# A change to a kernel

A Trainium2 kernel in raw Bass. Each change is traced through the code before it is run; then its result is given, and at the end why.

## The inputs

From the reference program:

~~~python
kernel_name = 'mk_seq_postln_d1_jaxref_r4_ce2c85'
~~~

The reference program's inputs, by name, type and shape:

~~~text
L0_attn_x: float32 [1, 4096, 256]
L0_attn_W_in: float32 [1024, 256]
L0_attn_W_conv: float32 [512, 1, 4]
L0_attn_b_conv: float32 [512]
L0_attn_W_dt: float32 [512, 512]
L0_attn_b_dt: float32 [512]
L0_attn_W_B: float32 [16, 512]
L0_attn_W_C: float32 [16, 512]
L0_attn_A_log: float32 [512, 16]
L0_attn_W_out: float32 [256, 512]
L0_ffn_router_weight: float32 [32, 256]
L0_ffn_e_score_bias: float32 [32]
L0_ffn_gate_up_proj: float32 [32, 256, 256]
L0_ffn_down_proj: float32 [32, 256, 128]
L0_ffn_shared_gate_w: float32 [256, 256]
L0_ffn_shared_up_w: float32 [256, 256]
L0_ffn_shared_down_w: float32 [256, 256]
~~~

## The kernel

This version passes the check below. Parts that the changes do not touch are left out, as marked.

~~~python
from contextlib import ExitStack
import concourse.bass as bass
from concourse import mybir
F32 = mybir.dt.float32
BF16 = mybir.dt.bfloat16
I32 = mybir.dt.int32
U32 = mybir.dt.uint32
ALU = mybir.AluOpType
ACT = mybir.ActivationFunctionType
AX = mybir.AxisListType
P = 128
D = 256
DI = 512
NST = 16
TAPS = 4
L = 4096
CH = 512
NCH = L // CH
KD = D // P
KI = DI // P
TS = CH // P
NT = L // P
E = 32
EI = 128
TOPK = 6
LN_EPS = 1e-5
NEVER, ZAPPED = -3.0e38, -3.2e38
NORM_MIN = 1e-12
CAP = L + P
NTILE = (L * TOPK) // P + E - 1 + 1
BC = 2 * NST
SW = 2 * NST
MH = KI // 2
HD = DI // 2
PE_STEPS = {
    0: [("RX", 0), ("RX", 1)], 1: [("IN", 0), ("IN", 1)], 2: [("IN", 2)], 3: [("IN", 3)],
    4: [("LG", 1), ("Z", 0)], 6: [("Z", 1)], 7: [("Z", 2)], 8: [("Z", 3)],
    9: [("RK", 0)], 10: [("GT", 0), ("GT", 1)],
    11: [("GT", 2), ("GT", 3), ("BC", 0)], 13: [("DT", 0)], 15: [("DT", 1)], 17: [("DT", 2)], 19: [("DT", 3)],
    21: [("OUT", 0)], 23: [("OUT", 1)],
}
LONG = {"BC", "DT"}
AHEAD = {"IN", "BC", "DT"}
BEHIND = {"GT", "OUT"}
LATE = {"RX", "LG", "RK", "PROB", "CHOOSE", "PLACE", "SCATTER"}
ACT_STEPS = {
    1: [("RX", 0), ("RX", 1)], 2: [("IN", 0)], 3: [("IN", 1)], 4: [("IN", 2)], 5: [("IN", 3)],
    6: [("PROB", 0), ("Z", 0)], 7: [("Z", 1)], 8: [("Z", 2)], 9: [("Z", 3), ("TANH", 0)],
    10: [("TANH", 1), ("TANH", 2)], 11: [("TANH", 3), ("GT", 0)], 12: [("GT", 1), ("GT", 2)], 13: [("GT", 3)],
    14: [("BC", 0)], 16: [("DT", 0)], 17: [("ABS", 0)], 18: [("DT", 1), ("EXP", 0)], 19: [("ABS", 1)],
    20: [("DT", 2), ("EXP", 1)], 21: [("ABS", 2)], 22: [("DT", 3), ("EXP", 2)], 23: [("ABS", 3)],
    24: [("EXP", 3)], 25: [("LN", 0)], 26: [("LN", 1)], 27: [("LN", 2)], 28: [("LN", 3)],
}
VE_STEPS = {
    1: [("GATE", 1)], 5: [("LG", 1)],
    6: [("CONV", 0), ("CONV", 1)], 7: [("Z", 0), ("CONV", 2), ("CONV", 3)], 8: [("CHOOSE", 0), ("Z", 1)],
    9: [("Z", 2)], 10: [("PLACE", 0), ("Z", 3)], 11: [("SILU", 0), ("SILU", 1)], 12: [("SILU", 2), ("SILU", 3)],
    15: [("BC", 0)], 17: [("GATE", 0)], 24: [("OUT", 0)], 26: [("OUT", 1), ("STATS", 0)],
    27: [("SOFT", 0)], 28: [("SOFT", 1)], 29: [("SOFT", 2)], 30: [("SOFT", 3), ("NORM", 0)],
}
AFTER = BEHIND | LATE | {"STATS", "NORM", "RSTD"}
POOL_STEPS = {s: [("SCATTER", k) for k in range((s - 11) * TS * TOPK // 21, (s - 10) * TS * TOPK // 21)]
              for s in range(11, SW)}
POOL_STEPS[SW - 3] += [("RSTD", 0)]
AGAIN = 100
MOVED = ("OUT", "STATS", "NORM", "RSTD")
def last_steps(steps, more):
    kept = {s: [u for u in of if u[0] not in MOVED] for s, of in steps.items()}
    return {s: kept.get(s, []) + more.get(s, []) for s in range(SW)}
LAST = {id(steps): last_steps(steps, more) for steps, more in (
    (PE_STEPS, {14: [("OUT", 0)], 15: [("OUT", 1)], 20: [("RX", AGAIN), ("RX", AGAIN + 1)], 22: [("LG", AGAIN + 1)],
                26: [("RK", AGAIN)]}),
    (ACT_STEPS, {21: [("RX", AGAIN), ("RX", AGAIN + 1)], 24: [("PROB", AGAIN)]}),
    (VE_STEPS, {16: [("OUT", 0)], 17: [("OUT", 1), ("STATS", 0)], 19: [("NORM", 0)], 23: [("LG", AGAIN + 1)],
                25: [("CHOOSE", AGAIN)], 27: [("PLACE", AGAIN)]}),
    (POOL_STEPS, {18: [("RSTD", 0)]}),
)}
AHEAD_TOO = AHEAD | {"TANH", "ABS", "EXP", "LN", "CONV", "SILU", "SOFT"}
BEHIND_TOO = BEHIND | {"STATS", "NORM", "RSTD"}
PROLOGUE = [("IN", m) for m in range(KI)] + [("BC", 0)] + [("DT", m) for m in range(KI)]
EPILOGUE = ([("GT", m) for m in range(KI)] + [("OUT", 0), ("OUT", 1)] + [("RX", 0), ("RX", 1), ("LG", 1), ("RK", 0)]
            + [("TOTAL", 1)])
def bank(use):
    return (use[1] + (use[0] == "DT")) % 2
def tasks(steps, s, ahead, behind, late):
    if not ahead:
        steps = LAST[id(steps)]
    return [u for u in steps.get(s, []) if (ahead or u[0] not in AHEAD_TOO) and (behind or u[0] not in BEHIND_TOO)
            and (late or u[0] not in LATE)]
def chunk_of(u, c, par):
    if u[0] in AHEAD_TOO:
        return c + 1, 1 - par
    if u[0] in BEHIND_TOO or (u[0] in LATE and u[1] >= AGAIN):
        return c - 1, 1 - par
    if u[0] in LATE:
        return c - 2, par
    return c, par
def body_uses(b, when):
    return [u for s in range(SW) for u in tasks(PE_STEPS, s, *when) if bank(u) == b]
def px_base(b, c):
    base = len([u for u in PROLOGUE if bank(u) == b])
    if isinstance(c, int) and c < 2:
        return base + (len(body_uses(b, (True, False, False))) if c else 0)
    return (base + len(body_uses(b, (True, False, False))) + len(body_uses(b, (True, True, False)))
            + (c - 2) * len(body_uses(b, (True, True, True))))
def use_no(u, c, when):
    b = bank(u)
    if isinstance(c, str) and c == "prologue":
        return [v for v in PROLOGUE if bank(v) == b].index(u)
    if isinstance(c, str) and c == "epilogue":
        before = px_base(b, NCH - 1) + len(body_uses(b, (False, True, True)))
        return before + [v for v in EPILOGUE if bank(v) == b].index(u)
    return px_base(b, c) + body_uses(b, when).index(u)
def transposes_of(u, c, when):
    if u[0] == "OUT":
        return [use_no(("GT", KI - 2 + v), c, when) for v in (0, 1)]
    if u[0] == "LG":
        return [use_no(("RX", u[1] - 1 + v), c, when) for v in (0, 1)]
    return None
def wait(eng, sem, value):
    if isinstance(value, int) and value <= 0:
        return
    eng.wait_ge(sem, value)
def chunks(eng, body):
    body(0, 0, (True, False, False))
    body(1, 1, (True, True, False))
    with eng.Fori(1, (NCH - 2) // 2) as i:
        body(2 * i, 0, (True, True, True))
        body(2 * i + 1, 1, (True, True, True))
    body(NCH - 2, 0, (True, True, True))
    body(NCH - 1, 1, (False, True, True))
class AfterScan:
    def __init__(self, nc, ctx, A):
        def sb(name, shape, dt=F32):
            return ctx.enter_context(nc.sbuf_tensor(name, shape, dt))
        def sem(name):
            return ctx.enter_context(nc.semaphore(name))
# ... lines 138 to 150 left out
        self.bias = sb("bias", [P, E])
        self.region = sb("region", [P, E])
        self.tri_f = sb("tri_f", [P, P])
        self.tri = sb("tri", [P, P], BF16)
        self.ones = sb("ones", [P, P], BF16)
        self.prob = sb("prob", [P, NT, E])
        self.rank = sb("rank", [P, NT, E])
        self.mask = sb("mask", [P, NT, E], BF16)
        self.masks = sb("masks", [P, E], BF16)
        self.msum = sb("msum", [P, E])
        self.corr = sb("corr", [P, TS, E + 2])
        self.zap = sb("zap", [P, TS, E + 2])
        self.top = sb("top", [P, TS, 8])
        self.rs = sb("rs", [P, TS])
        self.rows_at = sb("rows_at", [P, 2, TS, TOPK], U32)
        self.px = ctx.enter_context(nc.psum_tensor("px", [P, 2, CH], F32))
        self.x1_d = nc.dram_tensor("x1_rows", (L, D), F32, kind="Internal").ap()
        self.rows_d = nc.dram_tensor("expert_rows", (E * CAP, D), F32, kind="Internal").ap()
        self.s_xr = sem("xr_landed")
        self.s_route = sem("routing_constants_landed")
        self.px_full = [sem(f"px_full{i}") for i in range(2)]
        self.px_free = [sem(f"px_free{i}") for i in range(2)]
        self.g_done = sem("g_done")
        self.ln_step = sem("ln_step")
        self.seen = sem("wait_seen")
        self.var_done = sem("var_done")
        self.rstd_done = sem("rstd_done")
# ... lines 178 to 182 left out
        self.route = sem("route_step")
# ... lines 184 to 186 left out
    def load_constants(self, sp, A):
        for dst, src in (
            (self.w_r[:], A["router_T"].rearrange("(k p) e -> p k e", p=P)),
            (self.bias[:], A["router_bias"].partition_broadcast(P)),
            (self.region[:], A["region1"].partition_broadcast(P)),
            (self.tri_f[:], A["before"]),
        ):
            sp.dma_start(dst, src).then_inc(self.s_route, 16)
    def store_rows(self, sp, o, par):
        sp.wait_ge(self.x1_done, TS * (o + 1))
        sp.dma_start(self.x1_d.rearrange("(j p) d -> p j d", p=P)[:, bass.ds(o * TS, TS), :],
                     self.x1[:, par]).then_inc(self.x1_stored, 16)
    def tensor_use(self, pe, u, q, qpar, i, before=None):
# ... lines 200 to 202 left out
        px = self.px
        if kind == "GT" and m == 0:
            pe.wait_ge(self.g_done, 2 * TS * (q + 1))
        if kind == "RX" and m == 0:
            pe.wait_ge(self.x1_done, TS * (q + 1))
        if kind == "OUT" and m == 0 or kind == "LG":
            for v in (0, 1):
                pe.wait_ge(self.px_free[v], before[v] + 1)
        if kind == "RK":
            pe.wait_ge(self.mask_done, q + 1)
        wait(pe, self.px_free[b], i)
        if kind in ("GT", "RX"):
            for t in range(TS):
                src = self.g[:, t, m * P:(m + 1) * P] if kind == "GT" else self.x1[:, qpar, t, m * P:(m + 1) * P]
                mm = pe.transpose(px[:, b, t * P:(t + 1) * P], src, self.ident[:])
        elif kind == "OUT":
            for t in range(2):
                ts = 2 * m + t
                for k in range(KI):
                    mm = pe.matmul(px[:, b, t * D:(t + 1) * D], self.gT[:, k, ts * P:(ts + 1) * P], self.w_out[:, k, :],
                                   start=(k == 0 and t == 0), stop=(k == KI - 1), skip_group_check=True)
        elif kind == "LG":
            pe.wait_ge(self.s_route, 16 * 4)
            for t in range(TS):
                for k in range(KD):
                    mm = pe.matmul(px[:, b, t * E:(t + 1) * E], self.x1T[:, k, t * P:(t + 1) * P], self.w_r[:, k, :],
                                   start=(k == 0 and t == 0), stop=(k == KD - 1), skip_group_check=True)
        elif kind == "RK":
            for t in range(TS):
                terms = [(self.ones, self.masks[:])]
                terms += [(self.ones, self.mask[:, bass.ds(q * TS + v, 1), :]) for v in range(t)]
                terms += [(self.tri, self.mask[:, bass.ds(q * TS + t, 1), :])]
                for n, (lhsT, rhs) in enumerate(terms):
                    mm = pe.matmul(px[:, b, t * E:(t + 1) * E], lhsT[:], rhs, start=(n == 0 and t == 0),
                                   stop=(n == len(terms) - 1), skip_group_check=True)
        else:
            pe.wait_ge(self.rows_ready, q + 1)
            mm = pe.matmul(px[:, b, 0:E], self.ones[:], self.masks[:], start=True, stop=True)
        mm.then_inc(self.px_full[b], 1)
    def scalar_task(self, act, u, q, i):
        kind, m = u
        m = m % AGAIN
        b = bank(u)
        if kind == "PROB":
            act.wait_ge(self.logits_read, q + 1)
            pr = self.prob[:, bass.ds(q * TS, TS), :]
            act.activation(pr, pr, ACT.Exp).then_inc(self.exp_done, 1)
            return
        act.wait_ge(self.px_full[b], i + 1)
        dst = self.gT[:, m, :] if kind == "GT" else self.x1T[:, m, :]
        act.activation(dst, self.px[:, b, :], ACT.Copy).then_inc(self.px_free[b], 1)
    def pool_task(self, pool, u, q, qpar):
        kind, m = u
        m = m % AGAIN
        if kind == "RSTD":
            pool.wait_ge(self.var_done, q + 1)
            pool.tensor_tensor(self.rstd[:], self.var[:], self.half_c[:], ALU.pow).then_inc(self.rstd_done, 1)
        else:
            if m == 0:
                pool.wait_ge(self.rows_ready, q + 1)
                pool.sem_inc(self.seen, 1)
            t, k = m // TOPK, m % TOPK
            pool.indirect_dma_start(self.rows_d, bass.IndirectOffsetOnAxis(self.rows_at[:, qpar, t, k:k + 1], 0),
                                    self.x1[:, qpar, t, :], None).then_inc(self.scattered[qpar], 16)
    ROUTE_STEPS = 15
    def vector_task(self, ve, u, q, qpar, i):
        kind, m = u
        m = m % AGAIN
        b = bank(u)
        x1, xr, mv, stats = self.x1, self.xr, self.mv, self.stats
        here = bass.ds(q * TS, TS)
        prob = self.prob[:, here, :]
        slots, zap, top, rs = self.corr[:, :, 0:E], self.zap[:, :, 0:E], self.top, self.rs
        px3 = self.px[:, b, 0:TS * E].rearrange("p (t e) -> p t e", e=E)
        def then(ins):
            self.n += 1
            ins.then_inc(self.route, 1)
            ve.wait_ge(self.route, self.ROUTE_STEPS * q + self.n)
            ve.sem_inc(self.seen, 1)
        def rows(a):
            return a.unsqueeze(2).to_broadcast([P, TS, E])
        def cols(a):
            return a.unsqueeze(1).to_broadcast([P, TS, E])
        if kind == "OUT":
            ve.wait_ge(self.px_full[b], i + 1)
            ve.wait_ge(self.s_xr, 16 * (q + 1))
            r = xr[:, 2 * m:2 * m + 2, :]
            ve.tensor_tensor(r, self.px[:, b, :].rearrange("p (t d) -> p t d", t=2), r,
                             ALU.add).then_inc(self.px_free[b], 1)
        elif kind == "STATS":
            for v in (0, 1):
                ve.wait_ge(self.px_free[bank(("OUT", v))], i[v] + 1)
            for t in range(TS):
                ve.bn_stats(stats[:, t, :], xr[:, t, :]).then_inc(self.ln_step, 1)
            ve.wait_ge(self.ln_step, 2 * TS * q + TS)
            ve.sem_inc(self.seen, 1)
            for t in range(TS):
                ve.bn_aggr(mv[:, t, :], stats[:, t, :]).then_inc(self.ln_step, 1)
            ve.wait_ge(self.ln_step, 2 * TS * (q + 1))
            ve.tensor_scalar(self.var[:], mv[:, :, 1], LN_EPS, None, ALU.add).then_inc(self.var_done, 1)
        elif kind == "NORM":
            ve.wait_ge(self.rstd_done, q + 1)
            if not (isinstance(q, int) and q < 2):
                ve.wait_ge(self.x1_stored, 16 * (q - 1))
                ve.wait_ge(self.scattered[qpar], (q - qpar) * (8 * TS * TOPK))
            for t in range(TS):
                ve.tensor_scalar(x1[:, qpar, t, :], xr[:, t, :], mv[:, t, 0:1], self.rstd[:, t:t + 1],
                                 ALU.subtract, ALU.mult).then_inc(self.x1_done, 1)
        elif kind == "LG":
            self.n = 0
            ve.wait_ge(self.px_full[b], i + 1)
            then(ve.tensor_reduce(rs[:], px3, AX.X, ALU.max))
            ins = ve.tensor_tensor(prob, px3, rows(rs[:]), ALU.subtract)
            ins.then_inc(self.px_free[b], 1)
            ve.wait_ge(self.px_free[b], i + 1)
            ve.sem_inc(self.logits_read, 1)
        elif kind == "CHOOSE":
            ve.wait_ge(self.exp_done, q + 1)
            ve.sem_inc(self.seen, 1)
            then(ve.tensor_reduce(rs[:], prob, AX.X, ALU.add))
            then(ve.reciprocal(rs[:], rs[:]))
            then(ve.tensor_tensor(prob, prob, rows(rs[:]), ALU.mult))
            then(ve.tensor_tensor(slots, prob, cols(self.bias[:]), ALU.add))
            for t in range(TS):
                last = ve.max(top[:, t, :], self.corr[:, t, 0:E])
            then(last)
            then(ve.memset(top[:, :, TOPK:], NEVER))
            for t in range(TS):
                last = ve.match_replace(self.zap[:, t, :], top[:, t, :], self.corr[:, t, :], ZAPPED)
            then(last)
            ve.tensor_tensor(self.mask[:, here, :], zap, slots, ALU.not_equal).then_inc(self.mask_done, 1)
        elif kind == "PLACE":
            rank, mask = self.rank[:, here, :], self.mask[:, here, :]
            ve.wait_ge(self.px_full[b], i + 1)
            ve.tensor_copy(rank, px3).then_inc(self.px_free[b], 1)
            then(ve.tensor_tensor(zap, px3, cols(self.region[:]), ALU.add))
            then(ve.tensor_tensor(slots, zap, mask, ALU.mult))
            for t in range(TS):
                last = ve.max(top[:, t, :], self.corr[:, t, 0:E])
            then(last)
            if not (isinstance(q, int) and q < 2):
                ve.wait_ge(self.scattered[qpar], (q - qpar) * (8 * TS * TOPK))
            then(ve.tensor_scalar(self.rows_at[:, qpar], top[:, :, 0:TOPK], -1.0, None, ALU.add))
            then(ve.tensor_reduce(self.msum[:], mask.rearrange("p t e -> p e t"), AX.X, ALU.add))
            then(ve.tensor_tensor(self.msum[:], self.msum[:], self.masks[:], ALU.add))
            then(ve.tensor_copy(self.masks[:], self.msum[:]))
            ve.sem_inc(self.rows_ready, 1)
            assert self.n == self.ROUTE_STEPS, self.n
    def vector_constants(self, ve):
        ve.memset(self.half_c[:], -0.5)
        ve.memset(self.ones[:], 1.0)
        ve.memset(self.masks[:], 0.0)
        ve.memset(self.corr[:, :, E:], NEVER)
        ve.wait_ge(self.s_route, 16 * 4)
        ve.tensor_copy(self.tri[:], self.tri_f[:])
def mamba(nc, A, after):
    with ExitStack() as ctx:
        def sb(name, shape, dt=F32):
            return ctx.enter_context(nc.sbuf_tensor(name, shape, dt))
        def sem(name):
            return ctx.enter_context(nc.semaphore(name))
        g, xr, ident, w_out = after.g, after.xr, after.ident, after.w_out
        px, px_full, px_free, g_done = after.px, after.px_full, after.px_free, after.g_done
        w_in = sb("w_in", [P, KD, 2 * DI])
        w_dt = sb("w_dt", [P, KI, DI])
        w_bc = sb("w_bc", [P, KI, 3 * BC])
        w_conv = sb("w_conv", [P, KI, TAPS])
        b_conv = sb("b_conv", [P, KI])
        b_dt = sb("b_dt", [P, KI])
        a_neg = sb("a_neg", [P, KI, NST])
        sel_f = sb("sel_f", [3 * BC, BC])
        sel = sb("sel", [3 * BC, BC], BF16)
        xT = sb("xT", [P, 2, KD, CH])
        xin = sb("xin", [P, KI, TAPS - 1 + CH])
        u_sb = sb("u", [P, KI, CH])
        scr = sb("scr", [P, KI, CH])
        vb = sb("vb", [P, KI, CH])
        dt = sb("dt", [P, 2, KI, CH])
        dtu = sb("dtu", [P, KI, CH])
        dbu = sb("dbu", [P, 2, MH, CH])
        h = sb("h", [P, 2, MH, CH])
# ... lines 384 to 387 left out
        brow = scr[0:NST, 1, :]
        bc3 = sb("bc3", [3 * BC, 2, CH], BF16)
        bcr = scr[0:3 * BC, 0, :]
        b_dram = nc.dram_tensor("b_rows", (2, NST, CH), F32, kind="Internal").ap()
        carry = sb("carry", [P, NST, KI])
        y_ps = ctx.enter_context(nc.psum_tensor("y_ps", [P, TS, HD], F32))
        da_ps = ctx.enter_context(nc.psum_tensor("da_ps", [P, 2, CH], F32))
        cb_ps = ctx.enter_context(nc.psum_tensor("cb_ps", [P, 2, CH], F32))
# ... lines 396 to 422 left out
        NW = 10
        @block.sync
        def _(sp):
# ... lines 426 to 442 left out
            def load_rows(o):
                wait(sp, after.x1_done, TS * o)
                sp.dma_start(xr[:], x_d[:, bass.ds(o * TS, TS), :]).then_inc(after.s_xr, 16)
            def spread_rows(q, qpar):
                sp.wait_ge(brow_done, q + 1)
                sp.dma_start(b_dram[qpar], brow[:]).then_inc(brow_stored, 16)
                sp.wait_ge(brow_stored, 16 * (q + 1))
                for n in range(NST):
                    wait(sp, dbu_done, SW * q - NST + n + 1)
                    sp.dma_start(bb[:, n, :], b_dram[qpar, n].partition_broadcast(P)).then_inc(bb_landed[n], 16)
            def load_xT(q, qpar):
                wait(sp, tanh_z, TS * (q - 1))
                sp.dma_start(xT[:, qpar], xT_d[:, :, bass.ds(q * CH, CH)]).then_inc(s_xT[qpar], 16)
            def body(c, par):
                if not (isinstance(c, int) and c < 2):
                    after.store_rows(sp, c - 2, par)
                if not (isinstance(c, int) and c == 0):
                    load_rows(c - 1)
                if not (isinstance(c, int) and c + 2 >= NCH):
                    load_xT(c + 2, par)
                spread_rows(c + 1, 1 - par)
# ... lines 464 to 476 left out
        def _(pe):
            def part(u, k0, k1, q, qpar, i):
                kind, m = u
                b = bank(u)
                out = px[:, b, :]
                last = k1 == (KD if kind in ("IN", "Z") else KI)
                if k0 == 0:
                    if kind == "IN" and m == 0:
                        pe.wait_ge(s_xT[qpar], (q - qpar) * 8 + 16)
                    if kind == "BC":
                        pe.wait_ge(u_done, KI * (q + 1))
                    wait(pe, px_free[b], i)
                for k in range(k0, k1):
                    if kind == "IN":
                        lhsT, rhs = w_in[:, k, m * P:(m + 1) * P], xT[:, qpar, k, :]
                    elif kind == "Z":
                        lhsT, rhs = xT[:, qpar, k, m * P:(m + 1) * P], w_in[:, k, DI:2 * DI]
                    elif kind == "BC":
                        lhsT, rhs, out = w_bc[:, k, :], u_sb[:, k, :], px[0:3 * BC, b, :]
                    else:
                        lhsT, rhs = w_dt[:, k, m * P:(m + 1) * P], u_sb[:, k, :]
# ... lines 498 to 500 left out
            def spread_c(c, s, par):
                n = s % NST
                if s == 0:
                    pe.wait_ge(bc_step, 3 * (c + 1))
                wait(pe, hc_done, SW * c + s - 1)
                pe.matmul(cb_ps[:, s % 2, :], sel[:, NST + n:NST + n + 1].to_broadcast([3 * BC, P]), bc3[:, par, :],
                          start=True, stop=True).then_inc(cb_full, 1)
            def sum_states(c, s):
                pe.wait_ge(hc_done, SW * c + s + 1)
                if s % NST == 0:
                    wait(pe, g_done, TS * (2 * c + s // NST))
                for t in range(TS):
                    for m in range(MH):
                        mm = pe.matmul(y_ps[:, t, m * P:(m + 1) * P], hc[:, s % 2, m, t * P:(t + 1) * P],
                                       ident[:], is_transpose=True, start=(s % NST == 0 and m == 0 and t % 2 == 0),
                                       stop=(s % NST == NST - 1 and m == MH - 1 and t % 2 == 1), skip_group_check=True)
                mm.then_inc(ytr_done, 1)
# ... lines 518 to 522 left out
            def body(c, par, when):
                ahead, behind, late = when
                for s in range(SW):
                    if s > 0:
                        sum_states(c, s - 1)
                    elif behind:
                        sum_states(c - 1, SW - 1)
                    if s + 1 < SW:
                        spread_c(c, s + 1, par)
                    elif ahead:
# ... lines 533 to 545 left out
            chunks(pe, body)
            sum_states(NCH - 1, SW - 1)
        @block.scalar
        def _(act):
            def task(u, q, qpar, i, before=None):
                kind, m = u
                b = bank(u)
                if kind in ("IN", "Z", "BC", "DT"):
                    act.wait_ge(px_full[b], i + 1)
                if kind == "IN":
                    if m == 0:
                        act.wait_ge(head_done, q + 1)
                    act.activation(xin[:, m, TAPS - 1:], px[:, b, :], ACT.Copy).then_inc(px_free[b], 1)
                elif kind == "TANH":
                    act.wait_ge(conv_step, KI * TAPS * q + KI * (TAPS - 1) + m + 1)
                    if before is not None:
                        act.wait_ge(px_free[bank(("Z", TS - 1))], before + 1)
                    act.activation(scr[:, m, :], u_sb[:, m, :], ACT.Tanh).then_inc(tanh_u, 1)
                elif kind == "BC":
                    wait(act, brow_stored, 16 * q)
                    act.activation(brow[:], px[0:NST, b, :], ACT.Copy).then_inc(brow_done, 1)
                    act.activation(bc3[:, qpar, :], px[0:3 * BC, b, :], ACT.Copy).then_inc(bc_hi, 1)
                elif kind == "DT":
                    wait(act, dt_done, KI * q)
                    act.activation(vb[:, m, :], px[:, b, :], ACT.Identity, bias=b_dt[:, m:m + 1]).then_inc(px_free[b], 1)
                elif kind == "ABS":
                    act.wait_ge(px_free[bank(("DT", m))], i + 1)
                    act.wait_ge(bc_step, 3 * (q + 1))
                    act.wait_ge(brow_stored, 16 * (q + 1))
                    act.activation(scr[:, m, :], vb[:, m, :], ACT.Abs).then_inc(soft_abs, 1)
                elif kind == "EXP":
                    act.wait_ge(soft_abs, KI * q + m + 1)
                    act.activation(scr[:, m, :], scr[:, m, :], ACT.Exp, scale=-1.0).then_inc(soft_exp, 1)
                elif kind == "LN":
                    act.wait_ge(soft_exp, KI * q + m + 1)
                    act.activation(scr[:, m, :], scr[:, m, :], ACT.Ln, bias=1.0).then_inc(soft_log, 1)
                elif kind == "Z":
                    if m > 0:
                        act.wait_ge(px_free[1 - b], before + 1)
                    act.activation(thz[:], px[:, b, :], ACT.Tanh).then_inc(tanh_z, 1)
            def decay(c, par, s, m):
                n, mt = s % NST, s // NST * MH + m
                if n == 0 and m == 0:
                    act.wait_ge(dt_done, KI * c + mt + MH)
                wait(act, scan_done, (SW * c + s) * MH + m - 1)
                act.activation(da_ps[:, m, :], dt[:, par, mt, :], ACT.Exp,
                               scale=a_neg[:, mt, n:n + 1]).then_inc(da_full, 1)
            def keep_state(c, s):
                n, m0 = s % NST, s // NST * MH
                act.wait_ge(scan_done, (SW * c + s + 1) * MH)
                act.activation(carry[:, n, m0:m0 + MH], h[:, s % 2, :, CH - 1], ACT.Copy).then_inc(carry_done, 1)
            act.wait_ge(s_w, 16 * NW)
            act.activation(a_neg[:], a_neg[:], ACT.Exp).then_inc(prep, 1)
            act.wait_ge(prepv, 4)
            for kind in ("IN", "TANH", "BC", "DT", "ABS", "EXP", "LN"):
                for m in range(1 if kind == "BC" else KI):
                    of = ("DT", m) if kind == "ABS" else (kind, m)
                    task((kind, m), 0, 0, use_no(of, "prologue", None) if of in PROLOGUE else None)
            def body(c, par, when):
                ahead, behind, late = when
                for s in range(SW):
                    decay(c, par, s, 0)
                    if s > 0:
                        keep_state(c, s - 1)
                    elif behind:
                        keep_state(c - 1, SW - 1)
                    decay(c, par, s, 1)
                    for u in tasks(ACT_STEPS, s, *when):
                        q, qpar = chunk_of(u, c, par)
                        of = ("DT", u[1]) if u[0] == "ABS" else u
                        i = use_no(of, c, when) if of[0] in ("IN", "Z", "GT", "BC", "DT", "RX") else None
                        before = use_no(("Z", u[1] - 1), c, when) if u[0] == "Z" and u[1] > 0 else None
                        if u == ("TANH", KI - 1):
                            before = use_no(("Z", TS - 1), c, when)
                        if u[0] in AFTER:
# ... lines 621 to 625 left out
        def _(pool):
            def times_u(q, qpar, half):
                pool.wait_ge(dt_done, KI * q + MH * (half + 1))
                wait(pool, dbu_done, SW * (q - 1) + NST * (half + 1))
                r = slice(MH * half, MH * (half + 1))
                pool.tensor_tensor(dtu[:, r, :], dt[:, qpar, r, :], u_sb[:, r, :], ALU.mult).then_inc(dtu_done, 1)
            def times_b(c, s):
                n, half = s % NST, s // NST
                if n == 0:
                    pool.wait_ge(dtu_done, 2 * c + half + 1)
                if half == 0:
                    pool.wait_ge(bb_landed[n], 16 * (c + 1))
                wait(pool, scan_done, MH * (SW * c + s - 1))
                pool.tensor_tensor(dbu[:, s % 2], dtu[:, MH * half:MH * (half + 1), :],
                                   bb[:, n, :].unsqueeze(1).to_broadcast([P, MH, CH]), ALU.mult).then_inc(dbu_done, 1)
            times_u(0, 0, 0)
            def body(c, par, when):
                ahead, behind, late = when
                for s in range(SW):
                    times_b(c, s)
                    if s == 1:
                        times_u(c, par, 1)
                    for u in tasks(POOL_STEPS, s, *when):
                        after.pool_task(pool, u, *chunk_of(u, c, par))
                if ahead:
                    times_u(c + 1, 1 - par, 0)
            chunks(pool, body)
        @block.vector
        def _(ve):
            def task(u, q, qpar, i):
                kind, m = u
                b = bank(u)
                if kind == "CONV":
                    conv_tap(q, m, i)
                elif kind == "SILU":
                    ve.wait_ge(tanh_u, KI * q + m + 1)
                    ve.scalar_tensor_tensor(u_sb[:, m, :], scr[:, m, :], 1.0, u_sb[:, m, :],
                                            ALU.add, ALU.mult).then_inc(u_done, 1)
                elif kind == "BC":
                    bc_parts(q, qpar, b, i)
                elif kind == "SOFT":
                    ve.wait_ge(soft_log, KI * q + m + 1)
                    ve.scalar_tensor_tensor(dt[:, qpar, m, :], vb[:, m, :], 0.0, scr[:, m, :],
                                            ALU.max, ALU.add).then_inc(dt_done, 1)
                elif kind == "GATE":
                    ve.wait_ge(ytr_done, SW * q + NST * (m + 1))
                    for t in range(TS):
                        ve.tensor_tensor(g[:, t, m * HD:(m + 1) * HD], y_ps[:, t, :], zg[:, t, m * HD:(m + 1) * HD],
                                         ALU.mult).then_inc(g_done, 1)
                elif kind == "Z":
                    ve.wait_ge(tanh_z, TS * q + m + 1)
                    ve.scalar_tensor_tensor(zg[:, m, :], thz[:], 1.0, px[:, b, :], ALU.add, ALU.mult).then_inc(px_free[b], 1)
            def conv_tap(q, k, i):
                for m in range(KI):
                    src = xin[:, m, k:k + CH]
                    if k == 0:
                        if m == 0:
                            for v in (2, 3):
                                ve.wait_ge(px_free[bank(("IN", v))], i[v - 2] + 1)
                            wait(ve, dtu_done, 2 * q)
                        ve.tensor_scalar(u_sb[:, m, :], src, w_conv[:, m, 0:1], b_conv[:, m:m + 1],
                                         ALU.mult, ALU.add).then_inc(conv_step, 1)
                    else:
                        ve.wait_ge(conv_step, KI * TAPS * q + KI * (k - 1) + m + 1)
                        ve.scalar_tensor_tensor(u_sb[:, m, :], src, w_conv[:, m, k:k + 1], u_sb[:, m, :],
                                                ALU.mult, ALU.add).then_inc(conv_step, 1)
                if k == TAPS - 1:
                    ve.wait_ge(conv_step, KI * TAPS * (q + 1))
                    ve.tensor_copy(xin[:, :, 0:TAPS - 1], xin[:, :, CH:CH + TAPS - 1]).then_inc(head_done, 1)
            def bc_parts(q, par, b, i):
                lo, lo2 = slice(BC, 2 * BC), slice(2 * BC, 3 * BC)
                ve.wait_ge(bc_hi, q + 1)
                for r in (lo, lo2):
                    last = ve.tensor_tensor(bcr[r], px[r, b, :], bc3[r, par, :], ALU.subtract)
                last.then_inc(px_free[b], 1)
                ve.wait_ge(px_free[b], i + 1)
                for r in (lo, lo2):
                    last = ve.tensor_copy(bc3[r, par, :], bcr[r])
# ... lines 704 to 708 left out
            def scans(c, s):
                n, m0 = s % NST, s // NST * MH
                ve.wait_ge(dbu_done, SW * c + s + 1)
                wait(ve, hc_done, SW * c + s - 1)
                for m in range(MH):
                    ve.wait_ge(da_full, MH * (SW * c + s) + m + 1)
                    ve.tensor_tensor_scan(h[:, s % 2, m, :], da_ps[:, m, :], dbu[:, s % 2, m, :],
                                          carry[:, n, m0 + m:m0 + m + 1], ALU.mult, ALU.add).then_inc(scan_done, 1)
            def times_c(c, s):
                ve.wait_ge(cb_full, SW * c + s + 1)
                ve.wait_ge(scan_done, MH * (SW * c + s + 1))
                ve.tensor_tensor(hc[:, s % 2], h[:, s % 2],
                                 cb_ps[:, s % 2, :].unsqueeze(1).to_broadcast([P, MH, CH]),
                                 ALU.mult).then_inc(hc_done, 1)
# ... lines 723 to 731 left out
            ve.wait_ge(prepv, 4)
            for kind in ("CONV", "SILU", "BC", "SOFT"):
                for m in range(1 if kind == "BC" else KI):
                    i = ([use_no(("IN", v), "prologue", None) for v in (2, 3)] if kind == "CONV" else
                         use_no(("BC", 0), "prologue", None) if kind == "BC" else None)
                    task((kind, m), 0, 0, i)
            after.vector_constants(ve)
            def body(c, par, when):
                ahead, behind, late = when
                for s in range(SW):
                    scans(c, s)
                    for u in tasks(VE_STEPS, s, *when):
                        kind, m = u
                        if kind == "GATE" and m == 1:
                            if behind:
                                task(u, c - 1, 1 - par, None)
                            continue
                        q, qpar = chunk_of(u, c, par)
                        i = None
                        if kind == "CONV":
                            i = [use_no(("IN", v), c, when) for v in (2, 3)]
                        elif kind == "STATS":
                            i = [use_no(("OUT", v), c, when) for v in (0, 1)]
                        elif kind in ("OUT", "BC", "LG"):
                            i = use_no(u, c, when)
                        elif kind == "PLACE":
                            i = use_no(("RK", m), c, when)
                        if kind in AFTER:
                            after.vector_task(ve, u, q, qpar, i)
# ... lines 761 to 764 left out
                    elif behind:
                        times_c(c - 1, SW - 1)
            chunks(ve, body)
            times_c(NCH - 1, SW - 1)
            task(("GATE", 1), NCH - 1, 1, None)
GR = 8
def experts(nc, A, out, after):
    LAG = 3
    HALVES = 2
    with ExitStack() as ctx:
        def sb(name, shape, dt=F32):
            return ctx.enter_context(nc.sbuf_tensor(name, shape, dt))
        def sem(name):
            return ctx.enter_context(nc.semaphore(name))
        g, gT, x1T, px, ident = after.g, after.gT, after.x1T, after.px, after.ident
# ... lines 780 to 786 left out
        onef = sb("onef", [P, E])
        early = sb("early", [P, 2 * TOPK * D])
        slots = early[:, 0:NT * E].rearrange("p (j e) -> p j e", e=E)
        tmp = early[:, NT * E:2 * NT * E].rearrange("p (j e) -> p j e", e=E)
        gb = early[:].rearrange("p (r k d) -> p r k d", r=2, k=TOPK)
        top = sb("tops", [P, NT, 8])
        rs = sb("sums", [P, NT])
        results_at = sb("results_at", [P, NT, TOPK], U32)
        wk = sb("wk", [P, NT, TOPK])
        cnt = sb("cnt", [P, 8, E])
        cnt_i = sb("cnt_i", [P, 2, E], I32)
# ... lines 798 to 801 left out
        YR, XR = 8, 4
# ... lines 803 to 814 left out
        ps = ctx.enter_context(nc.psum_tensor("ps", [P, 6, CH], F32))
# ... lines 816 to 819 left out
        res_d = nc.dram_tensor("results", (NTILE * P, D), F32, kind="Internal").ap()
        tab_d = nc.dram_tensor("tile_table", (2, 2 * P), I32, kind="Internal").ap()
# ... lines 822 to 858 left out
        EARLY = 1
        assert NTILE % 8 == 0
        last_q, last_par = NCH - 1, 1
        def last_use(u):
            return use_no(u, "epilogue", None)
        block = ctx.enter_context(nc.Block())
        def pipeline(eng, step, peeled=1):
            for i in range(8 * peeled):
                step(i, i % 8)
            with eng.Fori(peeled, NTILE // 8) as k:
                for r in range(8):
                    step(8 * k + r, r)
            for i in range(NTILE, NTILE + 8):
                step(i, i - NTILE)
        def valid(i, lag):
            return not isinstance(i, int) or (0 <= i - lag < NTILE)
        def load_many(engine, row, most):
            return nc.values_load_multi_w_load_instructions(
                row, engines=[engine], min_val=0, max_val=most,
                skip_runtime_bounds_check_because="the table is worked out from counts and its tiles end at the last")[1]
        NC = 3
        x1_d, rows_d = after.x1_d, after.rows_d
        @block.sync
        def _(sp):
# ... lines 883 to 888 left out
            def load_x(c):
                sp.wait_ge(after.x1_stored, 16 * (c + 1))
                sp.dma_start(xall[:, c * TS:(c + 1) * TS, :],
                             x1_d.rearrange("(j p) d -> p j d", p=P)[:, c * TS:(c + 1) * TS, :]).then_inc(s_x[c], 16)
# ... lines 893 to 916 left out
            for par in range(2):
                sp.wait_ge(after.scattered[par], 16 * TS * TOPK * NCH // 2)
            first_rows = []
            def step(i, r):
                if r == 0:
                    first_rows[:] = load_many(mybir.EngineType.SP, tab_row[0:1, 1, bass.ds(LAG + i, 8)], E * CAP - P)
                if valid(i, 0):
                    wait(sp, tx_full, i - XR + 1)
                    sp.dma_start(xg[:, r % XR, :], rows_d[bass.ds(first_rows[r], P), :]).then_inc(xg_landed[r % XR], 16)
                if valid(i, 7):
                    sp.wait_ge(y_done, i - 6)
                    sp.dma_start(res_d[bass.ds((i - 7) * P, P), :], yb[:, (r + 1) % YR, :]).then_inc(y_stored[(r + 1) % YR], 16)
# ... lines 929 to 935 left out
        def _(pe):
            for u in EPILOGUE:
                after.tensor_use(pe, u, last_q, last_par, last_use(u), transposes_of(u, "epilogue", None))
            for v in (0, 1):
                pe.wait_ge(after.px_free[v], last_use(("TOTAL", 1) if v else ("RK", 0)) + 1)
            pe.wait_ge(s_c, 16 * NC)
            def shared(c):
# ... lines 943 to 1003 left out
        def _(act):
            for m in range(KI):
                after.scalar_task(act, ("GT", m), last_q, last_use(("GT", m)))
            for m in range(KD):
                after.scalar_task(act, ("RX", m), last_q, last_use(("RX", m)))
            after.scalar_task(act, ("PROB", 0), last_q, None)
            def shared(c):
                for k in range(KD):
                    act.wait_ge(tr_full, KD * c + k + 1)
                    wait(act, gu_full, 2 * HALVES * c)
                    act.activation(x1T[:, k, :], px[:, k, :], ACT.Copy).then_inc(tr_done, 1)
                for half in range(HALVES):
                    act.wait_ge(gu_full, 2 * (HALVES * c + half) + 1)
                    wait(act, dn_full, c)
                    act.activation(sg[:, half, :], gu_ps[:, half, 0, :], ACT.Silu).then_inc(sg_done, 1)
# ... lines 1019 to 1021 left out
            def step(i, r):
                if valid(i, 0):
                    act.wait_ge(tx_full, i + 1)
                    wait(act, tg_full, i - 1)
                    act.activation(xgT[:, r % 2, :], tx_ps[:, r % 2, :], ACT.Copy).then_inc(xgT_done, 1)
                if valid(i, 1):
                    q = (r + 1) % 2
                    act.wait_ge(tg_full, i)
                    wait(act, thm_done, i - 2)
                    act.activation(sg2[:, q, :], tg_ps[:, q, 0:EI], ACT.Silu).then_inc(tsg_done, 1)
# ... lines 1032 to 1035 left out
        def _(pool):
            def ln_rstd(g):
                pool.wait_ge(var_done, g + 1)
                pool.tensor_tensor(rstd[:, g * GR:(g + 1) * GR], var[:, g * GR:(g + 1) * GR], half[:, g * GR:(g + 1) * GR],
                                   ALU.pow).then_inc(rstd_done, 1)
            for m in range(TS * TOPK):
                if m == TS * TOPK // 2 + 1:
                    after.pool_task(pool, ("RSTD", 0), last_q, last_par)
# ... lines 1044 to 1050 left out
            for j in range(NT):
                wait(pool, added, TOPK * (j - 1))
                for k in range(TOPK):
                    pool.indirect_dma_start(gb[:, j % 2, k, :], None, res_d,
# ... lines 1055 to 1060 left out
        def _(ve):
            n = [0]
            def then(ins):
                n[0] += 1
                ins.then_inc(step2, 1)
                ve.wait_ge(step2, n[0])
                ve.sem_inc(after.seen, 1)
            def rows(a):
                return a.unsqueeze(2).to_broadcast([P, NT, E])
            def cols(a):
                return a.unsqueeze(1).to_broadcast([P, NT, E])
            ve.memset(zeros[:], 0.0).then_inc(zero_ready, 1)
# ... lines 1073 to 1078 left out
            def product(c):
                for half in range(HALVES):
                    s = HALVES * c + half
                    ve.wait_ge(sg_done, s + 1)
                    ve.wait_ge(gu_full, 2 * s + 2)
                    ve.tensor_tensor(sg[:, half, :], sg[:, half, :], gu_ps[:, half, 1, :], ALU.mult).then_inc(hm_done, 1)
            def add_shared(c):
                ve.wait_ge(dn_full, c + 1)
                ve.tensor_tensor(xall[:, c * TS:(c + 1) * TS, :], xall[:, c * TS:(c + 1) * TS, :], dn_ps[:],
                                 ALU.add).then_inc(dn_added, 1)
            C, N_, INC, EXC = (cnt[:, i, :] for i in range(4))
            ve.wait_ge(after.px_full[1], last_use(("TOTAL", 1)) + 1)
            then(ve.tensor_copy(C, px[:, 1, 0:E]))
            then(ve.tensor_tensor(cnt[:, 4, :], C, after.region[:], ALU.add))
            ve.tensor_scalar(cnt_i[:, 1, :], cnt[:, 4, :], -1.0, None, ALU.add).then_inc(pads_at, 1)
            ve.wait_ge(s_c, 16 * NC)
            then(ve.tensor_scalar(cnt_i[:, 0, :], C, float(P - 1), None, ALU.add))
# ... lines 1096 to 1110 left out
            then(ve.tensor_copy(tab_i[:, 0, :], tab[:, 2, :]))
            ve.tensor_tensor(tab_i[:, 1, :], tab[:, 4, :], tab[:, 5, :], ALU.add).then_inc(tab_ready, 1)
            for c in range(EARLY):
                product(c)
# ... lines 1115 to 1121 left out
            then(last)
            ve.tensor_scalar(results_at[:], top[:, :, 0:TOPK], -1.0, None, ALU.add).then_inc(results_ready, 1)
            then(ve.tensor_tensor(prob[:], prob[:], mask[:], ALU.mult))
            then(ve.tensor_reduce(rs[:], prob[:], AX.X, ALU.add))
# ... lines 1126 to 1129 left out
            def weights_in_order(i):
                k = i // 3
                if i % 3 == 0:
                    then(ve.tensor_tensor(tmp, slots, rows(top[:, :, k]), ALU.is_equal))
                elif i % 3 == 1:
                    then(ve.tensor_tensor(tmp, tmp, prob[:], ALU.mult))
                else:
                    then(ve.tensor_reduce(wk[:, :, k], tmp, AX.X, ALU.add))
                if i == 3 * TOPK - 1:
                    ve.sem_inc(weights_done, 1)
# ... lines 1140 to 1159 left out
            def normalise(g):
                ve.wait_ge(rstd_done, g + 1)
                for j in range(g * GR, (g + 1) * GR):
                    ve.tensor_scalar(xall[:, j, :], xall[:, j, :], mv[:, j, 0:1], rstd[:, j:j + 1],
                                     ALU.subtract, ALU.mult).then_inc(out_done, 1)
            for j in range(NT):
# ... lines 1166 to 1169 left out
                if j % TS == 0:
                    ve.wait_ge(dn_added, j // TS + 1)
                ve.wait_ge(gathered[j % 2], 16 * TOPK * (j // 2 + 1))
                for k in range(TOPK):
                    if k > 0:
                        ve.wait_ge(added, TOPK * j + k)
                    ve.scalar_tensor_tensor(xall[:, j, :], gb[:, j % 2, k, :], wk[:, j, k:k + 1], xall[:, j, :],
                                            ALU.mult, ALU.add).then_inc(added, 1)
                ve.wait_ge(added, TOPK * (j + 1))
                ve.bn_stats(stats[:, j, :], xall[:, j, :]).then_inc(ln_step, 1)
                ve.wait_ge(ln_step, 2 * j + 1)
                ve.bn_aggr(mv[:, j, :], stats[:, j, :]).then_inc(ln_step, 1)
                if j % GR == GR - 1:
                    g = slice(j + 1 - GR, j + 1)
                    ve.wait_ge(ln_step, 2 * j + 2)
                    ve.tensor_scalar(var[:, g], mv[:, g, 1], LN_EPS, None, ALU.add).then_inc(var_done, 1)
                if j % GR == 4 and j > GR:
                    normalise(j // GR - 1)
            normalise(NT // GR - 1)
def build(nc, A, out):
    with ExitStack() as ctx:
        after = AfterScan(nc, ctx, A)
        mamba(nc, A, after)
        experts(nc, A, out, after)
def kernel(**inputs):
# ... lines 1195 to 1197 left out
    def T(a):
        return np.swapaxes(np.asarray(a), -1, -2)
# ... lines 1200 to 1202 left out
    arrays = {
# ... lines 1204 to 1212 left out
        "ident": np.eye(P, dtype=np.float32), "sel3": np.tile(np.eye(BC, dtype=np.float32), (3, 1)),
# ... lines 1214 to 1216 left out
    A = {k: nc.dram_tensor(k + "_d", v.shape, F32, kind="ExternalInput").ap() for k, v in arrays.items()}
    out = nc.dram_tensor("out_d", (L, D), F32, kind="ExternalOutput").ap()
# ... lines 1219 to 1222 left out
~~~

## The check

Each version is built for the chip and then run in the instruction-level simulator with its race detector on. The run must end, and the outputs must be finite and agree with the reference within bounds. A version can fail by a data race, a semaphore race, a deadlock, NaN or inf, wrong values, a read of memory that it has not written, or a refusal by the build. The simulator fills memory that was never written with NaN and refuses most reads of bytes that still belong to an earlier tile. The race detector takes semaphore waits and drains, with what follows from them, as order. Queue order serves between TensorE's matmuls and transposes, except in the row-tile case below; on another engine it does not order a compute instruction's write after an earlier compute instruction's read, whatever the distance. It also counts as data races, when nothing orders them, two engines on one PSUM bank and 32-partition quadrant, reads included; two matmuls from different row tiles of one tiling mode into one bank and quadrant; and two Pool instructions in which different Q7 cores both read or both write the same 16 partitions, the cores being counted from each operand's start partition. A wait on an engine's compute instruction covers its earlier compute instructions. Most reads of SBUF or PSUM bytes last written under another tensor's name are refused, padding included.

## Change 1, to the kernel above

~~~diff
--- before.py
+++ after.py
@@ -33,34 +33,34 @@
 MH = KI // 2
 HD = DI // 2
 PE_STEPS = {
-    0: [("RX", 0), ("RX", 1)], 1: [("IN", 0), ("IN", 1)], 2: [("IN", 2)], 3: [("IN", 3)],
-    4: [("LG", 1), ("Z", 0)], 6: [("Z", 1)], 7: [("Z", 2)], 8: [("Z", 3)],
-    9: [("RK", 0)], 10: [("GT", 0), ("GT", 1)],
-    11: [("GT", 2), ("GT", 3), ("BC", 0)], 13: [("DT", 0)], 15: [("DT", 1)], 17: [("DT", 2)], 19: [("DT", 3)],
-    21: [("OUT", 0)], 23: [("OUT", 1)],
+    0: [("RX", 0), ("RX", 1)], 1: [("IN", 0)], 2: [("IN", 1)], 3: [("IN", 2)], 4: [("IN", 3)],
+    5: [("LG", 1), ("Z", 0)], 6: [("Z", 1)], 7: [("Z", 2)], 8: [("Z", 3)],
+    9: [("RK", 0)], 10: [("GT", 0), ("GT", 1)], 11: [("GT", 2), ("GT", 3)],
+    12: [("BC", 0)], 14: [("DT", 0)], 16: [("DT", 1)], 18: [("DT", 2)], 20: [("DT", 3)],
+    22: [("OUT", 0)], 24: [("OUT", 1)],
 }
 LONG = {"BC", "DT"}
 AHEAD = {"IN", "BC", "DT"}
 BEHIND = {"GT", "OUT"}
 LATE = {"RX", "LG", "RK", "PROB", "CHOOSE", "PLACE", "SCATTER"}
 ACT_STEPS = {
-    1: [("RX", 0), ("RX", 1)], 2: [("IN", 0)], 3: [("IN", 1)], 4: [("IN", 2)], 5: [("IN", 3)],
-    6: [("PROB", 0), ("Z", 0)], 7: [("Z", 1)], 8: [("Z", 2)], 9: [("Z", 3), ("TANH", 0)],
-    10: [("TANH", 1), ("TANH", 2)], 11: [("TANH", 3), ("GT", 0)], 12: [("GT", 1), ("GT", 2)], 13: [("GT", 3)],
-    14: [("BC", 0)], 16: [("DT", 0)], 17: [("ABS", 0)], 18: [("DT", 1), ("EXP", 0)], 19: [("ABS", 1)],
-    20: [("DT", 2), ("EXP", 1)], 21: [("ABS", 2)], 22: [("DT", 3), ("EXP", 2)], 23: [("ABS", 3)],
-    24: [("EXP", 3)], 25: [("LN", 0)], 26: [("LN", 1)], 27: [("LN", 2)], 28: [("LN", 3)],
+    2: [("RX", 0), ("RX", 1)], 3: [("IN", 0)], 4: [("IN", 1)], 5: [("IN", 2)], 6: [("IN", 3)],
+    7: [("Z", 0)], 8: [("PROB", 0), ("Z", 1)], 9: [("Z", 2)], 10: [("Z", 3), ("TANH", 0)],
+    11: [("TANH", 1), ("TANH", 2)], 12: [("TANH", 3), ("GT", 0)], 13: [("GT", 1), ("GT", 2)], 14: [("GT", 3)],
+    15: [("BC", 0)], 17: [("DT", 0)], 18: [("ABS", 0)], 19: [("DT", 1), ("EXP", 0)], 20: [("ABS", 1)],
+    21: [("DT", 2), ("EXP", 1)], 22: [("ABS", 2)], 23: [("DT", 3), ("EXP", 2)], 24: [("ABS", 3)],
+    25: [("EXP", 3)], 26: [("LN", 0), ("LN", 1)], 27: [("LN", 2)], 28: [("LN", 3)],
 }
 VE_STEPS = {
-    1: [("GATE", 1)], 5: [("LG", 1)],
-    6: [("CONV", 0), ("CONV", 1)], 7: [("Z", 0), ("CONV", 2), ("CONV", 3)], 8: [("CHOOSE", 0), ("Z", 1)],
-    9: [("Z", 2)], 10: [("PLACE", 0), ("Z", 3)], 11: [("SILU", 0), ("SILU", 1)], 12: [("SILU", 2), ("SILU", 3)],
-    15: [("BC", 0)], 17: [("GATE", 0)], 24: [("OUT", 0)], 26: [("OUT", 1), ("STATS", 0)],
-    27: [("SOFT", 0)], 28: [("SOFT", 1)], 29: [("SOFT", 2)], 30: [("SOFT", 3), ("NORM", 0)],
+    1: [("GATE", 1)],
+    7: [("LG", 1), ("CONV", 0), ("CONV", 1)], 8: [("Z", 0), ("CONV", 2), ("CONV", 3)], 9: [("CHOOSE", 0), ("Z", 1)],
+    10: [("Z", 2)], 11: [("PLACE", 0), ("Z", 3)], 12: [("SILU", 0), ("SILU", 1)], 13: [("SILU", 2), ("SILU", 3)],
+    16: [("BC", 0)], 18: [("GATE", 0)], 25: [("OUT", 0)], 27: [("OUT", 1), ("STATS", 0)],
+    28: [("SOFT", 0)], 29: [("SOFT", 1), ("SOFT", 2)], 30: [("SOFT", 3), ("NORM", 0)],
 }
 AFTER = BEHIND | LATE | {"STATS", "NORM", "RSTD"}
-POOL_STEPS = {s: [("SCATTER", k) for k in range((s - 11) * TS * TOPK // 21, (s - 10) * TS * TOPK // 21)]
-              for s in range(11, SW)}
+POOL_STEPS = {s: [("SCATTER", k) for k in range((s - 12) * TS * TOPK // 20, (s - 11) * TS * TOPK // 20)]
+              for s in range(12, SW)}
 POOL_STEPS[SW - 3] += [("RSTD", 0)]
 AGAIN = 100
 MOVED = ("OUT", "STATS", "NORM", "RSTD")
~~~

### Trace

1. The diff, hunk by hunk.
- PE_STEPS: IN, LG, Z0, BC, DT and OUT move to other steps. This touches both px banks and the px_full/px_free counts.
- ACT_STEPS: RX, IN, Z, TANH, GT, BC, DT, ABS and EXP are one step later. PROB moves from 6 to 8, now behind Z0. LN0 and LN1 share step 26.
- VE_STEPS: LG goes to 7 with CONV 0 and 1. Most others slip one step; SOFT1 and SOFT2 share 29; GATE0 goes from 17 to 18.
- POOL_STEPS: the 24 scatters are spread over steps 12..31 instead of 11..31.
- LAST is derived from these tables; its `more` lists are unchanged.

2. Do the use numbers change? `use_no` takes a task's index in `body_uses`, which follows PE order. Old order: RX0 RX1 IN0 IN1 IN2 IN3 LG Z0 Z1 Z2 Z3 RK GT0 GT1 GT2 GT3 BC DT0 DT1 DT2 DT3 OUT0 OUT1. The new table, read step by step, gives the same sequence. With `bank`, bank 0 holds RX0 IN0 IN2 Z0 Z2 RK GT0 GT2 BC DT1 DT3 OUT0, and bank 1 the rest. Every px value waited on stays what it was, so what remains is how the engines interleave.

3. Scatters: step 12 gives range(0, 24//20) = (0,1), and step 31 gives range(22, 480//20 = 24). All 24 appear once and in order. SCATTER 0 waits for `rows_ready` from PLACE at VE 11. Pool steps before 12 hold only `times_b` and `times_u`, and RSTD still follows in `POOL_STEPS[29]`. The NORM wait `(q - qpar) * (8 * TS * TOPK)` is 384 per earlier chunk of that parity, that is 24 × 16, so it still fits.

4. Deadlock, steps 0 to 7, a middle chunk. IN0 at PE 1 needs RX0 freed at ACT 2. ACT 2 first needs `keep_state(1)`, hence scans(1), which VE issues at the head of step 1. GATE1 at VE 1 needs sum_states(c-1,31) from PE 0, already issued. LG at PE 5 needs bank 1 free of IN3, at ACT 6. ACT 6 needs scans(5), whose `hc_done` need is times_c(3). Z1 at PE 6 needs LG freed at VE 7. There scans(7) needs times_c(5) and decay(7), both before any blocked PE item; LG's px_full comes from PE 5. The cycle does not form.

5. Steps 8 to 11. Is PROB behind Z0 on ACT a knot? Z0 at ACT 7 needs only px_full from PE 5. PROB at ACT 8 needs `logits_read` from VE 7. Z1 at ACT 8 needs Z0 freed at VE 8, whose scans(8) needs decay(8), issued before ACT's tasks of that step. CHOOSE at VE 9 needs PROB, and the VE Z1 behind it needs ACT 8. RK at PE 9 needs `mask_done` from VE 9 and bank 0 free of Z2 at VE 10. VE 10 needs times_c(8), with spread_c(8) at PE 7, and ACT 9's Z2, which waits for VE 9. times_c(9) needs spread_c(9) at PE 8, before RK. GT0 and GT1 at PE 10 wait for PLACE and Z3 at VE 11. times_c(10) at VE 11 needs spread_c(10), which PE 9 issues. All of this moves forward.

6. Steps 11 to 27. GT2 needs GT0 freed at ACT 12, and GT3 needs GT1 freed at ACT 13. ACT 13 needs scans(12), hence times_c(10). BC at PE 12 needs `u_done`, from SILU 2 and 3 at VE 13; those need TANH3 at ACT 12, which waits for Z3 freed at VE 11. VE 13's scans(13) needs times_c(11), whose spread_c(11) is at PE 10. DT1 at PE 16 needs BC freed at VE 16, behind `bc_hi` at ACT 15. DT2 at 18 needs ACT 17, DT3 at 20 needs ACT 19, OUT0 at 22 needs ACT 23's DT3. How LONG tasks are cut lies in left-out lines of part and body, but BC, DT and OUT all move by one step together, so their spacing holds.

7. GATE0 at 18 is the delicate one: sum_states(16) at PE 17 waits for `g_done` of `TS * (2 * c + 1)`, so PE stands there until VE 18. Does VE reach GATE0 without PE 17? scans(18) needs times_c(16) at VE 17 (spread_c(16) at PE 15) and decay(18), at the head of ACT 18. ACT 17's DT0 has its px_full from PE before 17. GATE0 needs `ytr_done` of `SW * q + 16`, from sum_states(15) at PE 16. DT1 there starts only after sum_states(15), and its BC wait is met at VE 16. times_c(17) comes after GATE0 and its spread_c(17) is at PE 16. No cycle.

8. Data order around the moved gate. zg is written by VE Z, read by GATE0. PE waits for Z3's px_free before GT1, or before DT0 at PE 14 in chunk 0, where GT is absent. sum_states(15) follows, so `ytr_done` carries the writes. GATE0 overwrites g's first half after GT's reads, because `ytr_done` is a later TensorE increment. In y_ps, sum_states(16) holds off until `g_done`, as the Trainium skill's PSUM page demands for two engines on one bank and quadrant.

9. scr, shared by TANH, bcr, brow and ABS. BC's ACT write follows `px_full`, which follows `u_done`, so SILU's reads are over. ABS waits for `bc_step` and `brow_stored`. EXP, LN and SOFT wait by per-m counts; pairing LN0 with LN1 and SOFT1 with SOFT2 keeps the order. TANH waits for `conv_step`, later on VE than the old SOFT reads. PROB works on its own chunk of prob, with CHOOSE behind `exp_done`. `then` counts are in LG, CHOOSE, PLACE order still, so ROUTE_STEPS holds.

10. Last chunk. PE: LG 5, Z 5..8, RK 9, GT 10 and 11, OUT 14 and 15. OUT0 waits for GT3 freed, now ACT 14; ACT 14 needs scans(13), which VE can issue. VE: OUT0 16, OUT1 and STATS 17, GATE0 18, NORM 19. Old step 17 had GATE0 first; now OUT1 and STATS precede it. They need PE 15 and their own counts, while PE 17 waits for GATE0. RSTD at Pool 18 needs STATS and scan_done of 34; NORM follows. The second RX, LG, PROB, CHOOSE, RK, PLACE stay in order at 20..27, and the EPILOGUE is untouched.

11. First chunks: chunk 0 has no LG, RK, GT or OUT. Z1 then waits for IN3 at ACT 6 and BC for Z2 at VE 10, both earlier. SP's `load_xT` waits for `tanh_z` of chunk c, at ACT 10, before BC's `brow_done` is needed; ABS0 at ACT 18 then finds `brow_stored` coming.

12. Weighing: no memory, count or operand changes, only step positions. The riskiest move is GATE0 at VE 18 with PE held at 17; `ve.wait_ge(ytr_done, SW * q + NST * (m + 1))`, met from PE 16, closes it. The left-out splitting of LONG tasks leaves a small doubt. The forecast is a pass.

Verdict before the run: it passes the check (chance of passing: 91 in 100).

### Result

The version failed with a data race.

~~~text
PsumBankConflict: PSUM bank conflict (core 0): PE WRITE(px) and the earlier DVE READ(px) both use PSUM bank 0, partitions 0-31, and nothing orders them: the earlier instruction is DVE instruction #408 and engine PE is only synchronized with DVE instructions through #407.
Prior Instruction I-8209 : DVE TensorTensor out=[dt.float32@zap_set:[[136, 128], [34, 4], [1, 32]]] in=[dt.float32@px_set:[[1024, 128], [1, 128]], dt.float32@region_set:[[32, 128], [0, 4], [1, 32]]] op=AluOpType.add  update:S[route_step]++1
Current Instruction I-1590 :  PE Matmult wait:S[px_free0]>=R[PE_tmp_1587] out=[dt.float32@px_set:[[1024, 128], [1, 128]]] in=[dt.float32@identity_set:[[128, 128], [1, 128]], dt.float32@g_set:[[2048, 128], [1, 128]]] start_tensor_calc=True stop_tensor_calc=True is_transpose=True tile_size=(128, 128) tile_position=(0, 0) 
~~~

## Trying a fix

PE's transpose of g into px bank 0 is GT0; DVE #408 is PLACE's `zap` add, still reading that bank. PLACE increments `px_free[b]` on the preceding `tensor_copy(rank, px3)`, #407, so GT0's wait covers only #407. Before, PLACE stood at VE 10, and `sum_states(9)` at PE 10 waited for `hc_done`, which `times_c(9)` likely raises after VE 10's tasks; that covered the add. The new `11: [("PLACE", 0), ("Z", 3)]` puts PLACE after `times_c(9)`, while GT0 stays at PE 10. The bank's release must follow both reads, unless another wait covers the later one. Running the add first and releasing on the copy supplies this wherever PLACE stands, last chunk included. LG and `bc_parts` already release on the last read.

~~~diff
--- before.py
+++ after.py
@@ -335,6 +335,6 @@
             rank, mask = self.rank[:, here, :], self.mask[:, here, :]
             ve.wait_ge(self.px_full[b], i + 1)
+            then(ve.tensor_tensor(zap, px3, cols(self.region[:]), ALU.add))
             ve.tensor_copy(rank, px3).then_inc(self.px_free[b], 1)
-            then(ve.tensor_tensor(zap, px3, cols(self.region[:]), ALU.add))
             then(ve.tensor_tensor(slots, zap, mask, ALU.mult))
             for t in range(TS):
~~~

The add now completes under its `route` wait before the copy releases the bank, so GT0 follows both reads. Each semaphore keeps its number of increments, `ROUTE_STEPS` stays 15, and `slots` still follows the finished `zap`. PE 9 issues `spread_c(10)` before RK, so holding GT0 until VE 11 closes no cycle. The remaining risk is a later fault in the middle or last chunks that this stop hid; the printed waits show none. Chance of passing: 89 in 100.

The patched version passed the check.

The pass confirms that releasing bank 0 on the later of the two px reads closes the race, and it showed no second fault. It does not test the place of `times_c(9)` on VE, which rests on left-out lines, and the patched version was not run on a chip. The patch cures the fault and keeps every moved step. It gives up the copy's freedom to start before the add has finished.

## Why change 1 failed

The check decides it: two engines on one PSUM bank and quadrant race unless waits or drains order them, and a wait on an engine's compute instruction covers its earlier compute instructions, not a later one. Besides `sum_states`, `spread_c(c, 11)` at PE 10 waits for the same `hc_done` count, so, on the same reading of where `times_c(9)` stands on VE, both gave cover before the change. The Trainium skill's PSUM page says such an overlap raises PSUM_COLLISION and colliding reads mostly return wrong data.

The trace in hindsight. Step 5 went wrong: "GT0 and GT1 at PE 10 wait for PLACE and Z3 at VE 11". That serves for the deadlock question, but as an order of accesses it is too strong, since GT0 waits only for the copy in `PLACE`. The step took the `px_free` increment for the end of `PLACE`, without checking which of the two px reads carried it. Both lines are printed, one directly below the other.

Comparing the two new positions, VE 11 against PE 10, would have shown that the `hc_done` cover was gone. Step 5 itself had placed `times_c(10)` at VE 11, so `times_c(9)` belonged to VE 10, ahead of the moved `PLACE`.

Step 8 checked data order only around the gate, and step 12 closed on "no memory, count or operand changes, only step positions", when order between engines was what the positions carried. The deadlock tracing of steps 4 to 7 is not contradicted by the runs.

To carry over. When a change shifts tasks between steps of a multi-engine schedule, check for each buffer that engines share that the releasing increment covers its last use. Where it does not, find which other wait covered the later use and whether the new positions keep it.
